# A change to a kernel

A Trainium2 kernel in raw Bass. Each change is traced through the code before it is run; then its result is given, and at the end why.

## The inputs

From the reference program:

~~~python
kernel_name = 'mk_seq_postln_d2_jaxref_r8_5dfd17'
~~~

The reference program's inputs, by name, type and shape:

~~~text
L0_attn_x: float32 [2, 1024, 128]
L0_attn_basis_q: float32 [32, 128]
L0_attn_phase_q: float32 [128, 32]
L0_attn_amp_q: float32 [128, 32]
L0_attn_basis_k: float32 [32, 128]
L0_attn_phase_k: float32 [128, 32]
L0_attn_amp_k: float32 [128, 32]
L0_attn_basis_v: float32 [32, 128]
L0_attn_phase_v: float32 [128, 32]
L0_attn_amp_v: float32 [128, 32]
L0_attn_basis_o: float32 [32, 128]
L0_attn_phase_o: float32 [128, 32]
L0_attn_amp_o: float32 [128, 32]
L0_ffn_router_w: float32 [128, 8]
L0_ffn_w1: float32 [8, 128, 512]
L0_ffn_b1: float32 [8, 512]
L0_ffn_w2: float32 [8, 512, 128]
L0_ffn_b2: float32 [8, 128]
L0_ffn_sw1: float32 [128, 512]
L0_ffn_sb1: float32 [512]
L0_ffn_sw2: float32 [512, 128]
L0_ffn_sb2: float32 [128]
L1_attn_W_in: float32 [128, 512]
L1_attn_conv_w: float32 [256, 1, 4]
L1_attn_conv_b: float32 [256]
L1_attn_W_x: float32 [256, 40]
L1_attn_W_dt: float32 [8, 256]
L1_attn_b_dt: float32 [256]
L1_attn_A_log: float32 [256, 16]
L1_attn_D: float32 [256]
L1_attn_W_out: float32 [256, 128]
L1_ffn_cn_w1: float32 [128, 128]
L1_ffn_cn_b1: float32 [128]
L1_ffn_cn_w2: float32 [128, 64]
L1_ffn_cn_b2: float32 [64]
L1_ffn_cn_w3: float32 [64, 32]
L1_ffn_cn_b3: float32 [32]
L1_ffn_cn_w4: float32 [32, 1]
L1_ffn_cn_b4: float32 [1]
L1_ffn_gc_w1: float32 [128, 64]
L1_ffn_gc_b1: float32 [64]
L1_ffn_gc_w2: float32 [64, 32]
L1_ffn_gc_b2: float32 [32]
L1_ffn_gc_w3: float32 [32, 1]
L1_ffn_gc_b3: float32 [1]
L1_ffn_adaptive_range: float32 [1]
~~~

## The kernel

This version passes the check below. Parts that the changes do not touch are left out, as marked.

~~~python
from contextlib import ExitStack
import concourse.bass as bass
from concourse import mybir
F32 = mybir.dt.float32
BF16 = mybir.dt.bfloat16
I32 = mybir.dt.int32
U32 = mybir.dt.uint32
ALU = mybir.AluOpType
ACT = mybir.ActivationFunctionType
AX = mybir.AxisListType.X
P = 128
B, L, C = 2, 1024, 128
NTOK = B * L
NT = NTOK // P
CH = 512
NCH = NTOK // CH
HEADS, HD, HARM = 16, 8, 32
UNITS = B * HEADS
ROWS = 9 * HD
KT = L // P
SCALE = HD ** -0.5
EPS = 1e-5
TWO_PI = 6.283185307179586
PI_HI = 6.28125
PI_MID = 0.0019350051879882812
PI_LO = TWO_PI - PI_HI - PI_MID
ROUND = 12582912.0
EXP, FF, CAP = 8, 512, 640
FT, ST = FF // P, CAP // P
SLOTS = EXP * CAP
SHARED_SCALE = 0.1
EXP_FLOOR = -87.3
GATE_EPS = 1.1920929e-07
DIN, ST_N, TAPS, RANK = 256, 16, 4, 8
DT = DIN // P
PER_B = DT * ST_N
CREDIT = 4
LOG_RATE_MAX = 80.0
CYCLES = 3
NET_LOADS = 22
NET_STEPS = 11
ARENA = 31 * 1024
B1_ROW, SB1_ROW, CONVB_ROW, BDT_ROW, D_ROW, CNB1_ROW, BROWS = 0, 32, 36, 38, 40, 42, 43
NPROB = 4
ITEMS, T_AT = 17, 4
MAXT_READ = 16 + T_AT + 1
LAST_READ = 16 + ITEMS + ITEMS * (UNITS - 2) + 1
class Chain:
    def __init__(self, eng, sem):
        self.eng, self.sem, self.n = eng, sem, 0
    def __call__(self, ins):
        self.mark(ins)
        self.wait()
    def mark(self, ins):
        ins.then_inc(self.sem, 1)
        self.n += 1
        return ins
    def wait(self):
        self.eng.wait_ge(self.sem, self.n)
def build(nc, a, out):
    ctx = ExitStack()
    with ctx:
        def sb(name, shape, dt=F32):
            return ctx.enter_context(nc.sbuf_tensor(name, shape, dt))
        def sem(name):
            return ctx.enter_context(nc.semaphore(name))
        def dram(name, shape, dt=F32):
            return nc.dram_tensor(name, shape, dt, kind="Internal").ap()
        pair = [ctx.enter_context(nc.psum_tensor(f"pair{i}", [P, 2 * CH], F32)) for i in range(4)]
# ... lines 70 to 73 left out
        head_out_d = dram("head_out_d", [UNITS, 2, HD + 1, L])
        slot_x_d = dram("slot_x_d", [SLOTS + NTOK, C + 1])
        picked_d = dram("picked_d", [2 * NTOK + SLOTS, C])
        brow = sb("brow", [BROWS, P])
        biasT = sb("biasT", [P, BROWS])
# ... lines 79 to 82 left out
        xres = xnum[:, :, 0:C]
        xT = sb("xT", [P, NTOK])
        wph = sb("wph", [P, 4, HARM])
        wam = sb("wam", [P, 4, HARM])
        wtmp = sb("wtmp", [P, 3, P])
        basis = sb("basis", [P, C])
# ... lines 89 to 91 left out
        AR = sb("arena", [P, ARENA])
        used = [0]
        def ar(nfloat):
            at = used[0]
            used[0] += nfloat
            assert used[0] <= ARENA, used[0]
            return AR[:, at:at + nfloat]
        q_split = ar(3 * NTOK // 2).bitcast(BF16).rearrange("p (a n) -> p a n", a=3)
        k_split = ar(3 * NTOK // 2).bitcast(BF16).rearrange("p (a n) -> p a n", a=3)
        resid = ar(NTOK).rearrange("p (c n) -> p c n", c=4)
        vtok = ar(NT * HEADS * HD).rearrange("p (b h k d) -> p b h k d", b=B, h=HEADS, k=KT)
        qbuf = ar(4 * L // 2).bitcast(BF16).rearrange("p (s n) -> p s n", s=4)
# ... lines 104 to 113 left out
        used[0] = 0
        o_par = ar(2 * NTOK).rearrange("p (s n) -> p s n", s=2)
        den = ar(2 * L // 4).rearrange("p (s n) -> p s n", s=2)
        onorm = ar(NTOK)
        used[0] = 7 * NTOK
        acc = ar(NTOK).rearrange("p (t c) -> p t c", t=NT)
        picked = ar(2 * NTOK).rearrange("p (w t c) -> p w t c", w=2, t=NT)
        used[0] = 0
        w1r = ar(2 * FF).rearrange("p (s f) -> p s f", s=2)
# ... lines 123 to 133 left out
        before = sb("before", [P, P], BF16)
# ... lines 135 to 139 left out
        R = {n: sb("r_" + n, [P, EXP, NT]) for n in ("lg", "ls", "ex", "gates", "t1", "t2")}
        RW = {n: sb("rw_" + n, [P, 2, EXP, NT]) for n in ("mask", "incl", "pos", "keep", "t")}
# ... lines 142 to 151 left out
        back_i = sb("back_i", [P, 2, ST], I32)
        used[0] = 0
        uu = ar(B * DT * L).rearrange("p (g n) -> p g n", g=B * DT)
        delta = ar(B * DT * L).rearrange("p (g n) -> p g n", g=B * DT)
        du = ar(B * DT * L).rearrange("p (g n) -> p g n", g=B * DT)
        gate = ar(B * DT * L).rearrange("p (g n) -> p g n", g=B * DT)
        bc_parts = ar(NTOK // 2).bitcast(BF16)
        low = xT[:, :]
        ring0 = used[0]
        dA = ar(2 * L).rearrange("p (s n) -> p s n", s=2)
        Bs = ar(2 * L).rearrange("p (s n) -> p s n", s=2)
        dBu = ar(2 * L).rearrange("p (s n) -> p s n", s=2)
        hh = ar(4 * L).rearrange("p (s n) -> p s n", s=4)
        used[0] = ring0
        sp_l = ar(4 * L).rearrange("p (s n) -> p s n", s=4)
        sp_w = ar(4 * L).rearrange("p (s n) -> p s n", s=4)
        bc_r = ar(NTOK)
        bc_p2 = ar(NTOK // 2).bitcast(BF16)
        used[0] = 0
        m1 = ar(NTOK).rearrange("p (c n) -> p c n", c=NCH)
        m2 = ar(2 * CH).rearrange("p (g n) -> p g n", g=2)
        m3 = ar(CH)
        tf = ar(NTOK).rearrange("p (c n) -> p c n", c=NCH)
        tw_in = ar(NTOK).rearrange("p (c n) -> p c n", c=NCH)
        cpl = ar(NTOK).rearrange("p (c n) -> p c n", c=NCH)
        prod = ar(NTOK).rearrange("p (c n) -> p c n", c=NCH)
        win = sb("win", [P, 2 * DIN])
        convw = sb("convw", [P, DT, TAPS])
        wx = sb("wx", [P, DT, RANK + 2 * ST_N])
        wx3 = sb("wx3", [P, DT, 104])
        wdt = sb("wdt", [P, DIN])
        alog = sb("alog", [P, DT, ST_N])
        wout = sb("wout", [P, DT, C])
        sel = sb("sel", [96, 2 * ST_N, P], BF16)
        cw1, cw2, cw3, cw4 = (sb(f"cw{j + 1}", [P, n]) for j, n in enumerate((P, P // 2, P // 4, 1)))
        cb2, cb3, cb4 = sb("cb2", [P, 1]), sb("cb3", [P, 1]), sb("cb4", [P, 1])
        gw = [sb(f"gw{j}", sh) for j, sh in ((1, [P, 64]), (2, [64, 32]), (3, [32, 1]))]
        gb1, gb2, gb3 = sb("gb1", [64, 1]), sb("gb2", [32, 1]), sb("gb3", [P, 1])
        w4b, gw3b = sb("w4b", [P, P]), sb("gw3b", [32, P])
        rng = sb("rng", [P, 1])
        sgn = sb("sgn", [P, 1])
        gmean = sb("gmean", [P, 2, B])
        g1, g2, gf = sb("g1", [64, B]), sb("g2", [32, B]), sb("gf", [P, B])
        c_in = sb("c_in", [P, 4, B])
        ln_stats = sb("ln_stats", [P, NT, 6])
        lnv = sb("lnv", [P, NT, 2])
        def one(tile, g):
            return tile[:, bass.ds(g, 1), :].rearrange("p o n -> p (o n)")
        S = {}
        def s_(name):
            if name not in S:
                S[name] = sem(name)
            return S[name]
        def ln_start(dve, v, ch, t0, n):
            for t in range(t0, t0 + n):
                ch.mark(v.bn_stats(ln_stats[:, t, :], xres[:, t, :]))
            ch.wait()
            for t in range(t0, t0 + n):
                ch.mark(v.bn_aggr(lnv[:, t, :], ln_stats[:, t, :]))
            ch.wait()
            v.tensor_scalar(lnv[:, t0:t0 + n, 1], lnv[:, t0:t0 + n, 1], EPS, None, ALU.add).then_inc(s_("ln_var"), 1)
        def ln_end(dve, v, ch, t0, n, count, ready):
            dve.wait_ge(s_("ln_sqrt"), count)
            ch(v.reciprocal(lnv[:, t0:t0 + n, 1], lnv[:, t0:t0 + n, 1]))
            for t in range(t0, t0 + n):
                last = v.tensor_scalar(xres[:, t, :], xres[:, t, :], lnv[:, t, 0:1], lnv[:, t, 1:2], ALU.subtract, ALU.mult)
                last.then_inc(s_(ready), 1)
        block = ctx.enter_context(nc.Block())
        @block.sync
        def _(sp):
            for j, n in enumerate("qkvo"):
                sp.dma_start(wph[:, j, :], a[f"L0_attn_phase_{n}"]).then_inc(s_("phase_loaded"), 16)
            for j, n in enumerate("qkvo"):
                sp.dma_start(wam[:, j, :], a[f"L0_attn_amp_{n}"]).then_inc(s_("amp_loaded"), 16)
            for row, n, src in ((B1_ROW, 32, a["L0_ffn_b1"].rearrange("e (f p) -> (e f) p", p=P)),
                                (SB1_ROW, 4, a["L0_ffn_sb1"].rearrange("(f p) -> f p", p=P)),
                                (CONVB_ROW, 2, a["L1_attn_conv_b"].rearrange("(f p) -> f p", p=P)),
                                (BDT_ROW, 2, a["L1_attn_b_dt"].rearrange("(f p) -> f p", p=P)),
                                (D_ROW, 2, a["L1_attn_D"].rearrange("(f p) -> f p", p=P)),
                                (CNB1_ROW, 1, a["L1_ffn_cn_b1"].rearrange("(f p) -> f p", p=P))):
                sp.dma_start(brow[row:row + n, :], src).then_inc(s_("brow_loaded"), 16)
            sp.dma_start(sw1[:, :], a["L0_ffn_sw1"]).then_inc(s_("ffn_loaded"), 16)
            sp.dma_start(sw2[:, :, :], a["L0_ffn_sw2"].rearrange("(f p) c -> p f c", p=P)).then_inc(s_("ffn_loaded"), 16)
            sp.dma_start(sb2[:, :], bass.AP(tensor=a["L0_ffn_sb2"].tensor, offset=0, ap=[[0, P], [1, C]]))\
                .then_inc(s_("ffn_loaded"), 16)
            sp.dma_start(b2all[:, :, :], bass.AP(tensor=a["L0_ffn_b2"].tensor, offset=0, ap=[[0, P], [C, EXP], [1, C]]))\
                .then_inc(s_("ffn_loaded"), 16)
            sp.dma_start(rw[:, :], a["L0_ffn_router_w"]).then_inc(s_("ffn_loaded"), 16)
            m, f = "L1_attn_", "L1_ffn_"
            for dst, src in ((win[:, :], a[m + "W_in"]),
                             (convw[:, :, :], bass.AP(tensor=a[m + "conv_w"].tensor, offset=0, ap=[[TAPS, P], [P * TAPS, DT], [1, TAPS]])),
                             (wx[:, :, :], a[m + "W_x"].rearrange("(t p) c -> p t c", p=P)),
                             (wdt[96:96 + RANK, :], a[m + "W_dt"]),
                             (alog[:, :, :], a[m + "A_log"].rearrange("(t p) c -> p t c", p=P)),
                             (wout[:, :, :], a[m + "W_out"].rearrange("(t p) c -> p t c", p=P))):
                sp.dma_start(dst, src).then_inc(s_("mixer_loaded"), 16)
            def column(t):
                return t.rearrange("(p o) -> p o", o=1)
            def everywhere(t):
                return bass.AP(tensor=t.tensor, offset=0, ap=[[0, P], [1, 1]])
# ... lines 252 to 261 left out
            def store_parts(b):
                for which, (split, dst) in enumerate(((q_split, q_parts_d), (k_split, k_parts_d))):
                    sp.wait_ge(s_("split_done"), 4 * b + 2 * which + 2)
                    own, other = ((3, 1), (1, 3))[which]
                    for k in range(3):
                        sp.dma_start(bass.AP(tensor=dst.tensor, offset=(b * HEADS * ROWS + other * k) * L,
                                             ap=[[9 * L, P], [own * L, 3], [1, L]]),
                                     split[:, :, b * L:(b + 1) * L]).then_inc(s_(f"parts_stored{b}"), 16)
# ... lines 270 to 272 left out
            def load_unit(u, slot):
                for buf, parts in ((qbuf, q_parts_d), (kbuf, k_parts_d)):
                    sp.dma_start(buf[0:ROWS, slot, :], bass.AP(tensor=parts.tensor, offset=u * ROWS * L, ap=[[L, ROWS], [1, L]]))\
                        .then_inc(s_(f"unit_loaded{slot}"), 16)
            def load_max(count, slot, m):
                sp.wait_ge(s_("ring_read"), count)
                sp.dma_start(qbuf[96:99, slot, :], mT[0:24, m, :]).then_inc(s_(f"max_loaded{slot}"), 16)
            def load_heads(u, n, loaded):
                row, b = (u % HEADS) * HD, u // HEADS
                for par in range(2):
                    src = bass.AP(tensor=head_out_d.tensor, offset=(u * 2 + par) * (HD + 1) * L,
                                  ap=[[2 * (HD + 1) * L, n], [L, HD], [1, L]])
                    sp.dma_start(o_par[row:row + n * HD, par, b * L:(b + 1) * L], src).then_inc(s_(loaded), 16)
            def load_dens(b, loaded):
                for par in range(2):
                    src = bass.AP(tensor=head_out_d.tensor, offset=((b * HEADS * 2 + par) * (HD + 1) + HD) * L,
                                  ap=[[L // 4, 4], [2 * (HD + 1) * L, HEADS], [1, L // 4]])
                    sp.dma_start(den[64 * b:64 * b + 64, par, :], src).then_inc(s_(loaded), 16)
            def store_head(u, s, pars=range(2)):
                sp.wait_ge(s_("pv_copied"), u + 2)
                for par in pars:
                    for qh in range(2):
                        g = 2 * par + qh
                        dst = bass.AP(tensor=head_out_d.tensor, offset=((u * 2 + par) * (HD + 1)) * L + qh * CH,
                                      ap=[[L, HD + 1], [1, CH]])
                        sp.dma_start(dst, pvs[32 * g:32 * g + HD + 1, s, :]).then_inc(s_(f"head_stored{s}"), 16)
# ... lines 299 to 310 left out
            for k in range(4):
                sp.dma_start(picked_d[k * (NTOK // 2):(k + 1) * (NTOK // 2), :].rearrange("(p r) c -> p (r c)", p=P),
                             zero[:, 0:NTOK // 2 // P * C]).then_inc(s_("rows_zeroed"), 16)
            sp.wait_ge(s_("parts_stored1"), 6 * 16)
            def unit(i, s, last):
                u = 4 * i + s
                if not (last and s > 0):
                    sp.wait_ge(s_("st_done"), KT * u + 1)
                    load_unit(u + 3, (s + 3) % 4)
                if not (last and s == 3):
                    load_max(LAST_READ if last and s == 2 else MAXT_READ + ITEMS * (u + 1), (s + 1) % 4, (s + 1) % 2)
                store_head(u, s % 2, range(1) if last and s == 3 else range(2))
                if last and s == 1:
                    for parity in range(2):
                        sp.wait_ge(s_(f"head_stored{parity}"), 4 * 16 * (UNITS // 2 - 2) + 16)
                    load_heads(HEADS, HEADS - 4, "o_loaded1")
# ... lines 327 to 339 left out
            def load_weights(e, s):
                sp.dma_start(w1r[:, s, :], bass.AP(tensor=a["L0_ffn_w1"].tensor, offset=e * C * FF, ap=[[FF, C], [1, FF]]))\
                    .then_inc(s_(f"expert_loaded{s}"), 16)
                sp.dma_start(w2r[:, s, :, :], bass.AP(tensor=a["L0_ffn_w2"].tensor, offset=e * FF * C,
                                                      ap=[[C, P], [P * C, FT], [1, C]])).then_inc(s_(f"expert_loaded{s}"), 16)
            def load_slots(e, s):
                sp.dma_start(xer[:, s, :, :], bass.AP(tensor=slot_x_d.tensor, offset=e * CAP * (C + 1),
                                                      ap=[[C + 1, P], [P * (C + 1), ST], [1, C + 1]]))\
                    .then_inc(s_(f"slots_loaded{s}"), 16)
# ... lines 349 to 354 left out
            def expert_io(i, s):
                e = 2 * i + s
                sp.wait_ge(s_("xeT_done"), e + 1)
                sp.wait_ge(s_("number_kept"), e + 1)
                load_slots(e + 2, s)
                sp.wait_ge(s_("ye_ready"), e + 2)
                load_weights(e + 2, s)
# ... lines 362 to 366 left out
            for gi in range(4):
                for w in range(2):
                    sp.dma_start(picked[:, w, 4 * gi:4 * gi + 4, :],
                                 picked_d[w * NTOK + gi * CH:w * NTOK + (gi + 1) * CH, :].rearrange("(t p) c -> p t c", p=P))\
                        .then_inc(s_(f"picked{gi}"), 16)
            def twist(i, c):
                for dst, src in ((0, 64), (32, 96), (64, 0), (96, 32)):
                    sp.dma_start(tw_in[dst:dst + 32, c, :], xT[src:src + 32, c * CH:(c + 1) * CH])\
                        .then_inc(s_(f"twisted{c}"), 16)
            with sp.Fori(0, CYCLES) as i:
                for c in range(NCH):
                    sp.wait_ge(s_("state_ready"), NCH * i + c + 1)
                    twist(i, c)
            for gi in range(4):
# ... lines 381 to 385 left out
        def _(pool):
            g = nc.gpsimd
            ch = Chain(pool, s_("pool_chain"))
            ch(g.memset(ident[:], 0.0))
            g.affine_select(out=ident[:], in_=ident[:], compare_op=ALU.not_equal, fill=1.0, base=0,
                            pattern=[[-1, P]], channel_multiplier=1).then_inc(s_("ident_ready"), 1)
            ch(g.memset(ident_b[:], 0.0))
            ch(g.affine_select(out=ident_b[:], in_=ident_b[:], compare_op=ALU.not_equal, fill=1.0, base=0,
                               pattern=[[-1, P]], channel_multiplier=1))
            ch(g.iota(xnum[:, :, C:C + 1].rearrange("p t o -> p (t o)"), pattern=[[P, NT]], base=1, channel_multiplier=1,
                      allow_small_or_imprecise_dtypes=True))
            ch(g.memset(qbuf[64:128, :, :], 0.0))
# ... lines 398 to 404 left out
            def stage_v(u, s):
                src = vtok[:, :, :, :, :].rearrange("p b h k d -> p (b h) k d")
                return g.tensor_copy(vst[:, s, :, 0:HD], src[:, bass.ds(u, 1), :, :].rearrange("p o k d -> p (o k) d"))
            def split_max(v, s, c):
                pool.wait_ge(s_("max_ready"), v + 1)
                c(g.tensor_tensor(mparts[:, s, 0:8], rowmax[:, s, :], neg1[:, :], ALU.mult))
                c(g.tensor_tensor(mneg[:, 1, :], rowmax[:, s, :], mparts[:, s, 0:8], ALU.add))
                c(g.tensor_tensor(mparts[:, s, 8:16], mneg[:, 1, :], neg1[:, :], ALU.mult))
                c(g.tensor_tensor(mneg[:, 2, :], mneg[:, 1, :], mparts[:, s, 8:16], ALU.add))
                g.tensor_tensor(mparts[:, s, 16:24], mneg[:, 2, :], neg1[:, :], ALU.mult)\
                    .then_inc(s_("max_split"), 1)
# ... lines 416 to 418 left out
            ch.wait()
            ch.mark(g.affine_select(out=before[:], in_=ones_b[:], compare_op=ALU.is_gt, fill=0.0, base=0,
                                    pattern=[[1, P]], channel_multiplier=-1))
            ch.mark(g.iota(rank[:], pattern=[[-1, EXP], [0, NT]], base=EXP, channel_multiplier=0,
                           allow_small_or_imprecise_dtypes=True))
            ch.mark(g.iota(first[:], pattern=[[CAP, EXP], [-P, NT]], base=-SLOTS, channel_multiplier=-1,
                           allow_small_or_imprecise_dtypes=True))
            ch.mark(g.iota(spill[:], pattern=[[P, NT]], base=SLOTS, channel_multiplier=1,
                           allow_small_or_imprecise_dtypes=True))
            ch.mark(g.iota(slot_n[:], pattern=[[0, EXP], [P, ST]], base=0, channel_multiplier=1,
                           allow_small_or_imprecise_dtypes=True))
            ch.mark(g.iota(vacant[:], pattern=[[CAP, EXP], [P, ST]], base=NTOK + 1, channel_multiplier=1,
                           allow_small_or_imprecise_dtypes=True))
            ch(g.memset(carry[:], 1.0))
# ... lines 433 to 449 left out
                def __init__(self, start):
                    self.start, self.n = start, 0
                def __call__(self, ins):
                    ins.then_inc(s_("pool_chain"), 1)
                    self.n += 1
                    pool.wait_ge(s_("pool_chain"), self.start + self.n)
# ... lines 456 to 458 left out
            def unit(i, s, last):
                u = 4 * i + s
                if not (last and s == 3):
                    pool.wait_ge(s_("probs_free"), NPROB + KT * u)
                    stage_v(u + 1, (s + 1) % 2).then_inc(s_("v_staged"), 1)
                if not (last and s > 1):
                    pool.wait_ge(s_("ring_full"), MAXT_READ + ITEMS * u)
                    split_max(u + 2, s % 2, At(base + 8 + 4 * u))
# ... lines 467 to 479 left out
            for w in range(2):
                pool.wait_ge(s_("slot_ready"), w + 1)
                for t in range(NT):
                    g.indirect_dma_start(out=slot_x_d[:, :], out_offset=bass.IndirectOffsetOnAxis(ap=slot_i[:, w, t:t + 1], axis=0),
                                         in_=xnum[:, t, :], in_offset=None).then_inc(s_("scattered"), 16)
            with pool.Fori(0, EXP // 2) as i:
                for s in range(2):
# ... lines 487 to 489 left out
                    for k in range(ST):
                        g.indirect_dma_start(out=picked_d[:, :],
                                             out_offset=bass.IndirectOffsetOnAxis(ap=back_i[:, s, k:k + 1], axis=0),
                                             in_=yer[:, s, k, :], in_offset=None).then_inc(s_(f"ye_stored{s}"), 16)
                    pool.wait_ge(s_(f"ye_stored{s}"), ST * 16 * (i + 1))
                    pool.sem_inc(s_("ye_left"), 1)
# ... lines 496 to 508 left out
            with pool.Fori(0, B) as bb:
                for n in range(ST_N):
                    for d in range(DT):
                        U = CREDIT + PER_B * bb + DT * n + d + 1
# ... lines 513 to 519 left out
        def _(act):
# ... lines 521 to 529 left out
            for c in range(0, NCH, 2):
                act.wait_ge(s_("xT_done"), c + 1)
                sc.copy(xT[:, c * CH:(c + 1) * CH], bank[c][:, :]).then_inc(s_("xT_copied_a"), 1)
            n = 0
            for b in range(B):
# ... lines 535 to 546 left out
            def exps(G, kt, w):
                act.wait_ge(s_("st_done"), G + 2)
                act.wait_ge(s_("probs_free"), G + 1)
                sc.activation(probs[:, kt % NPROB, :], st_pair[kt % 2][:, :], ACT.Exp, scale=SCALE)\
                    .then_inc(s_("exp_done"), 1)
# ... lines 552 to 574 left out
            for b in range(B):
# ... lines 576 to 578 left out
                for c in (2 * b, 2 * b + 1):
                    act.wait_ge(s_("x1T_done"), c + 1)
                    sc.copy(xT[:, c * CH:(c + 1) * CH], bank[c][:, :]).then_inc(s_("x1T_copied"), 1)
            act.wait_ge(s_("biasT_ready"), 1)
            act.wait_ge(s_("logits_shifted"), 1)
# ... lines 584 to 591 left out
            def expert_act(i, s):
                e = 2 * i + s
                act.wait_ge(s_("ye_done"), e + 1)
                for f in range(FT):
                    act.wait_ge(s_("up_done"), FT * e + f + 1)
                    sc.activation(hT[:, f, :].rearrange("p (h n) -> p h n", h=2),
                                  pair[1 + f % 2][:, :].rearrange("p (h n) -> p h n", h=2)[:, :, 0:CAP // 2],
                                  ACT.Silu, bias=biasT[:, bass.ds(FT * e + f, 1)]).then_inc(s_("up_act"), 1)
# ... lines 600 to 605 left out
            for c in range(NCH):
                act.wait_ge(s_("x2T_done"), c + 1)
                sc.copy(xT[:, c * CH:(c + 1) * CH], bank[c][:, :]).then_inc(s_("x2T_copied"), 1)
            def silu_u(q):
                act.wait_ge(s_("taps_done"), q + 1)
                sc.activation(uu[:, q, :], uu[:, q, :], ACT.Silu).then_inc(s_("u_ready"), 1)
# ... lines 612 to 645 left out
            with act.Fori(0, B) as bb:
                for n in range(ST_N):
                    U = CREDIT + PER_B * bb + DT * n + 1
# ... lines 649 to 659 left out
            for c in range(NCH):
                act.wait_ge(s_("x3T_done"), c + 1)
                sc.copy(xT[:, c * CH:(c + 1) * CH], bank[c][:, :]).then_inc(s_("state_ready"), 1)
            act.wait_ge(s_("net_loaded"), NET_LOADS * 16)
            act.wait_ge(s_("global_mm"), 1)
# ... lines 665 to 670 left out
            with act.Fori(0, CYCLES) as i:
# ... lines 672 to 680 left out
                for c in range(NCH):
                    act.wait_ge(s_("net_mm"), NET_STEPS * i + 7 + c + 1)
                    act.wait_ge(s_("state_ready"), NCH * i + c + 1)
                    sc.activation(tf[:, c, :], bank[c][:, :], ACT.Tanh, bias=cb4[:, :], scale=0.5).then_inc(s_("net_act"), 1)
            for gi in range(4):
                act.wait_ge(s_("ln_var"), 12 + gi + 1)
                sc.activation(lnv[:, 4 * gi:4 * gi + 4, 1], lnv[:, 4 * gi:4 * gi + 4, 1], ACT.Sqrt).then_inc(s_("ln_sqrt"), 1)
        @block.vector
        def _(dve):
            v = nc.vector
            ch = Chain(dve, s_("dve_chain"))
            dve.wait_ge(s_("phase_loaded"), 4 * 16)
            ph = wph[:, :, :].rearrange("p j h -> p (j h)")
            ch(v.tensor_scalar(wtmp[:, 1, :], ph, 1.0 / TWO_PI, 0.25, ALU.mult, ALU.add))
            ch(v.tensor_scalar(wtmp[:, 0, :], wtmp[:, 1, :], ROUND, None, ALU.add))
            ch(v.tensor_scalar(wtmp[:, 1, :], wtmp[:, 0, :], ROUND, None, ALU.subtract))
            ch(v.scalar_tensor_tensor(wtmp[:, 0, :], wtmp[:, 1, :], -PI_HI, ph, ALU.mult, ALU.add))
            ch(v.scalar_tensor_tensor(wtmp[:, 2, :], wtmp[:, 1, :], -PI_MID, wtmp[:, 0, :], ALU.mult, ALU.add))
            ch(v.scalar_tensor_tensor(wtmp[:, 0, :], wtmp[:, 1, :], -PI_LO, wtmp[:, 2, :], ALU.mult, ALU.add))
            ch(v.tensor_scalar(wtmp[:, 2, :], wtmp[:, 0, :], TWO_PI / 4, 3.1415925, ALU.add, ALU.min))
            v.tensor_scalar(wtmp[:, 0, :], wtmp[:, 2, :], -3.1415925, None, ALU.max).then_inc(s_("args_ready"), 1)
            for c in range(1, NCH, 2):
                dve.wait_ge(s_("xT_done"), c + 1)
                v.tensor_copy(xT[:, c * CH:(c + 1) * CH], bank[c][:, :]).then_inc(s_("xT_copied_v"), 1)
            dve.wait_ge(s_("sin_done"), 1)
            dve.wait_ge(s_("amp_loaded"), 4 * 16)
            v.tensor_tensor(wtmp[:, 2, :], wtmp[:, 1, :], wam[:, :, :].rearrange("p j h -> p (j h)"), ALU.mult)\
                .then_inc(s_("wcos_ready"), 1)
            dve.wait_ge(s_("wcosT_done"), 1)
            v.tensor_copy(wcosT[:], bank[4][:, 0:P]).then_inc(s_("wcosT_copied"), 1)
            dve.wait_ge(s_("weff_done"), 1)
            for j in range(4):
                v.tensor_copy(weff[:, j, :], bank[4 + j][:, 256:256 + C]).then_inc(s_("weff_copied"), 1)
            dve.wait_ge(s_("brow_done"), 1)
            v.tensor_copy(biasT[:, :], bank[5][:, 0:BROWS]).then_inc(s_("biasT_ready"), 1)
            n = 0
            for b in range(B):
                for w, split in ((0, q_split), (1, k_split)):
                    for c in (2 * b, 2 * b + 1):
                        dve.wait_ge(s_("part1_done"), n + 1)
                        if n >= 4:
                            dve.wait_ge(s_("split_done"), n - 3)
                        v.tensor_tensor(resid[:, n % 4, :], bank[4 * w + c][:, :], split[:, 0, c * CH:(c + 1) * CH],
                                        ALU.subtract).then_inc(s_("resid_done"), 1)
                        dve.wait_ge(s_("resid_done"), n + 1)
                        dve.wait_ge(s_("part2_done"), n + 1)
                        v.tensor_tensor(split[:, 2, c * CH:(c + 1) * CH], resid[:, n % 4, :],
                                        split[:, 1, c * CH:(c + 1) * CH], ALU.subtract).then_inc(s_("split_done"), 1)
                        n += 1
            def reduce_pass(v_unit, mslot, item0, maxT_slot):
                k = 0
                for n in range(16):
                    if n == T_AT and maxT_slot is not None:
                        dve.wait_ge(s_("ring_full"), item0 + k + 1)
                        v.tensor_copy(mT[0:24, maxT_slot, :], ring_bank[k % 3][0:24, 0:P]).then_inc(s_("ring_read"), 1)
# ... lines 736 to 742 left out
                v.tensor_tensor(rowmax[:, mslot, :], mx[:, mslot, :, 0], mx[:, mslot, :, 1], ALU.max)\
                    .then_inc(s_("max_ready"), 1)
            reduce_pass(0, 0, 0, None)
            reduce_pass(1, 1, 16, 0)
            def normalise(b, dens, spread_banks):
                rows, sl = slice(64 * b, 64 * b + 64), slice(b * L, (b + 1) * L)
                dve.wait_ge(s_(dens), (4, 2)[b] * 16)
                ch(v.tensor_tensor(den[rows, 0, :], den[rows, 0, :], den[rows, 1, :], ALU.add))
                v.reciprocal(den[rows, 1, :], den[rows, 0, :]).then_inc(s_("recip_ready"), 1)
                dve.wait_ge(s_(f"o_loaded{b}"), 4 * 16)
                ch(v.tensor_tensor(o_par[:, 0, sl], o_par[:, 0, sl], o_par[:, 1, sl], ALU.add))
                for h in range(2):
                    c = 2 * b + h
                    dve.wait_ge(s_("recip_spread"), c + 1)
                    v.tensor_tensor(onorm[:, c * CH:(c + 1) * CH], o_par[:, 0, c * CH:(c + 1) * CH], spread_banks[h],
                                    ALU.mult).then_inc(s_("onorm_ready"), 1)
            def project(b, out_banks):
                for h in range(2):
                    gi = 2 * b + h
                    dve.wait_ge(s_("attn_done"), gi + 1)
                    xg = xres[:, 4 * gi:4 * gi + 4, :]
                    ch(v.tensor_tensor(xg, xg, out_banks[h].rearrange("p (t c) -> p t c", t=4), ALU.add))
                    ln_start(dve, v, ch, 4 * gi, 4)
            def unit(i, s, last):
                u = 4 * i + s
                dve.wait_ge(s_(f"max_loaded{(s - 1) % 4}"), 16 * (i + (1 if s else 0)) + 16)
                if not (last and s >= 2):
                    reduce_pass(u + 2, s % 2, 33 + ITEMS * u, (s + 1) % 2)
                elif s == 2:
                    dve.wait_ge(s_("ring_full"), 33 + ITEMS * u + 1)
                    v.tensor_copy(mT[0:24, 1, :], ring_bank[0][0:24, 0:P]).then_inc(s_("ring_read"), 1)
                    normalise(0, "o_loaded0", bank[1:3])
                else:
                    project(0, bank[0:2])
# ... lines 777 to 800 left out
            def place(w):
# ... lines 802 to 808 left out
                if w == 0:
                    ch.mark(v.tensor_scalar(cap1[:, :], incl[:, 0, :, NT - 1], float(CAP), None, ALU.min))
                else:
                    ch(v.tensor_tensor(pos[:, 1], pos[:, 1], cap1[:, :].unsqueeze(2).to_broadcast([P, EXP, NT]), ALU.add))
# ... lines 813 to 817 left out
            place(0)
            ch(v.tensor_scalar(t2, ls, EXP_FLOOR, None, ALU.max))
            ch(v.scalar_tensor_tensor(t1, mask[:, 0], EXP_FLOOR, t2, ALU.mult, ALU.add))
            ch(v.reduce_max(rt[:, 2, :], et(t1), AX))
# ... lines 822 to 831 left out
            ch(v.tensor_tensor(second[:, :, :], slot_n[:, :, :], cap1[:, :].unsqueeze(2).to_broadcast([P, EXP, ST]), ALU.is_ge))
            ch(v.tensor_scalar(second[:, :, :], second[:, :, :], float(NTOK), -1.0, ALU.mult, ALU.add))
            wte = lambda ap: ap.rearrange("p w e t -> p w t e")
            for w in range(2):
                ch(v.tensor_tensor(tw[:, w], gates, keep[:, w], ALU.mult))
            ch(v.tensor_reduce(rt2[:, 3], wte(tw), AX, ALU.add))
            ch(v.tensor_tensor(rt[:, 0, :], rt2[:, 3, 0, :], rt2[:, 3, 1, :], ALU.add))
            ch(v.tensor_scalar(rt[:, 1, :], rt[:, 0, :], GATE_EPS, None, ALU.max))
            ch(v.reciprocal(rt[:, 2, :], rt[:, 1, :]))
            ch(v.tensor_tensor(rt2[:, 4], rt2[:, 3], rt[:, 2, :].unsqueeze(1).to_broadcast([P, 2, NT]), ALU.mult))
# ... lines 842 to 847 left out
            def copy_xeT(e, s, i, first):
                dve.wait_ge(s_("xeT_done"), e + 1)
                v.tensor_copy(xeT[:, s, :], pair[0][:, 0:CAP]).then_inc(s_("xeT_ready"), 1)
                dve.wait_ge(s_(f"slots_loaded{s}"), 16 * i + 16)
                if not first:
                    dve.wait_ge(s_("back_ready"), e)
                v.tensor_copy(number[:, s, :], xer[:, s, :, C:C + 1].rearrange("p t o -> p (t o)"))\
                    .then_inc(s_("number_kept"), 1)
# ... lines 856 to 893 left out
            for q in range(B * DT):
# ... lines 895 to 900 left out
                ins.then_inc(s_("taps_done"), 1)
            v.tensor_scalar(alog[:, :, :], alog[:, :, :], LOG_RATE_MAX, None, ALU.min).then_inc(s_("rate_step"), 1)
            dve.wait_ge(s_("rate_step"), 2)
            v.tensor_scalar(alog[:, :, :], alog[:, :, :], -1.0, None, ALU.mult).then_inc(s_("rate_step"), 1)
            for b in range(B):
                sl = slice(b * L, (b + 1) * L)
# ... lines 907 to 914 left out
            for q in range(B * DT):
# ... lines 916 to 918 left out
                dve.wait_ge(s_("sp_exp"), q + 1)
                v.tensor_scalar(sp_w[:, q, :], du[:, q, :], 1.0, None, ALU.add).then_inc(s_("sp_w_ready"), 1)
                dve.wait_ge(s_("sp_w_ready"), q + 1)
                v.scalar_tensor_tensor(du[:, q, :], sp_w[:, q, :], -1.0, du[:, q, :], ALU.add, ALU.subtract)\
# ... lines 923 to 933 left out
            with dve.Fori(0, B) as bb:
                for n in range(ST_N):
                    U = CREDIT + PER_B * bb + DT * n + 1
# ... lines 937 to 956 left out
            for gi in range(4):
                dve.wait_ge(s_("mixer_out"), gi + 1)
                xg = xres[:, 4 * gi:4 * gi + 4, :]
                ch(v.tensor_tensor(xg, xg, bank[gi][:, :].rearrange("p (t c) -> p t c", t=4), ALU.add))
                ln_start(dve, v, ch, 4 * gi, 4)
                if gi > 0:
                    ln_end(dve, v, ch, 4 * gi - 4, 4, 8 + gi, "x3_ready")
            ln_end(dve, v, ch, 12, 4, 12, "x3_ready")
            dve.wait_ge(s_("net_loaded"), NET_LOADS * 16)
            ch.mark(v.tensor_copy(gw3b[:, :], gw[2][:, 0:1].to_broadcast([32, P])))
            ch.mark(v.tensor_copy(w4b[:, :], cw4[:, 0:1].to_broadcast([P, P])))
            ch(v.tensor_scalar(cb4[:, :], cb4[:, :], 0.5, None, ALU.mult))
            ch(v.tensor_scalar(gb3[:, :], gb3[:, :], 0.5, None, ALU.mult))
            for b in range(B):
                dve.wait_ge(s_("state_ready"), 2 * b + 2)
                ch(v.tensor_reduce(gmean[:, 0, b:b + 1], xT[:, b * L:(b + 1) * L], AX, ALU.add))
            v.tensor_scalar(gmean[:, 1, :], gmean[:, 0, :], 1.0 / L, None, ALU.mult).then_inc(s_("mean_ready"), 1)
            dve.wait_ge(s_("global_act"), 3)
            ch(v.tensor_scalar(c_in[:, 0, :], gf[:, :], 0.7, None, ALU.mult))
            ch(v.tensor_scalar(c_in[:, 1, :], c_in[:, 0, :], rng[:, :], 0.1, ALU.mult, ALU.add))
            ch(v.tensor_scalar(c_in[:, 2, :], c_in[:, 1, :], sgn[:, :], None, ALU.mult))
            ch(v.tensor_scalar(c_in[:, 3, 0:1], rng[:, :], sgn[:, :], 0.3, ALU.mult, ALU.mult))
            with dve.Fori(0, CYCLES) as i:
                for c in range(NCH):
                    dve.wait_ge(s_("net_act"), NET_STEPS * i + 7 + c + 1)
                    v.tensor_scalar(cpl[:, c, :], tf[:, c, :], c_in[:, 3, 0:1], c_in[:, 2, c // 2:c // 2 + 1],
                                    ALU.mult, ALU.add).then_inc(s_("coupled"), 1)
                    dve.wait_ge(s_("coupled"), 2 * (NCH * i + c) + 1)
                    dve.wait_ge(s_(f"twisted{c}"), 64 * (i + 1))
                    v.tensor_tensor(prod[:, c, :], cpl[:, c, :], tw_in[:, c, :], ALU.mult).then_inc(s_("coupled"), 1)
                    dve.wait_ge(s_("coupled"), 2 * (NCH * i + c) + 2)
                    xc = xT[:, c * CH:(c + 1) * CH]
                    v.tensor_tensor(xc, xc, prod[:, c, :], ALU.add).then_inc(s_("state_ready"), 1)
            for gi in range(4):
                dve.wait_ge(s_("back_done"), gi + 1)
                xg = xres[:, 4 * gi:4 * gi + 4, :]
                ch(v.tensor_tensor(xg, xg, bank[gi][:, :].rearrange("p (t c) -> p t c", t=4), ALU.add))
                ln_start(dve, v, ch, 4 * gi, 4)
                if gi > 0:
                    ln_end(dve, v, ch, 4 * gi - 4, 4, 12 + gi, "x4_ready")
            ln_end(dve, v, ch, 12, 4, 16, "x4_ready")
        @block.tensor
        def _(pe):
            t = nc.tensor
            pe.wait_ge(s_("ident_ready"), 1)
            pe.wait_ge(s_("x_loaded"), 32)
            for c in range(NCH):
                for k in range(4):
                    last = t.transpose(bank[c][:, k * P:(k + 1) * P], xres[:, 4 * c + k, :], ident[:])
                last.then_inc(s_("xT_done"), 1)
            pe.wait_ge(s_("wcos_ready"), 1)
            t.transpose(bank[4][:, 0:P], wtmp[:, 2, :], ident[:]).then_inc(s_("wcosT_done"), 1)
            pe.wait_ge(s_("basis_loaded"), 4 * 16)
            pe.wait_ge(s_("wcosT_copied"), 1)
            for j in range(4):
                last = t.matmul(bank[4 + j][:, 256:256 + C], basis[32 * j:32 * j + 32, :], wcosT[32 * j:32 * j + 32, :],
                                start=True, stop=True)
# ... lines 1014 to 1020 left out
            for b in range(B):
                for w in range(2):
                    for c in (2 * b, 2 * b + 1):
                        t.matmul(bank[4 * w + c][:, :], weff[:, w, :], xT[:, c * CH:(c + 1) * CH], start=True, stop=True)\
                            .then_inc(s_("qk_done"), 1)
            for c in range(NCH):
                pe.wait_ge(s_("resid_done"), (2, 2, 6, 6)[c])
                for k in range(4):
                    tt = 4 * c + k
                    last = t.matmul(bank[c][:, k * P:(k + 1) * P], xT[:, tt * P:(tt + 1) * P], weff[:, 2, :],
                                    start=True, stop=True)
                last.then_inc(s_("v_done"), 1)
# ... lines 1033 to 1036 left out
            def ring_wait(item0, k):
                if isinstance(item0, int) and item0 == 0:
                    if k >= 3:
                        pe.wait_ge(s_("ring_read"), k - 2)
                else:
                    pe.wait_ge(s_("ring_read"), item0 + (k - 2 if k >= 3 else 0))
            def s_half(slot, n, item0, k):
                ring_wait(item0, k)
                t.matmul(ring_bank[k % 3], qbuf[0:96, slot, (n // 2) * P:(n // 2 + 1) * P],
                         kbuf[0:96, slot, (n % 2) * CH:(n % 2 + 1) * CH], start=True, stop=True).then_inc(s_("ring_full"), 1)
            def max_T(m, mslot, item0, k):
                pe.wait_ge(s_("max_split"), m + 1)
                ring_wait(item0, k)
                t.matmul(ring_bank[k % 3][0:24, 0:P], mparts[:, mslot, :], ident_b[:], start=True, stop=True)\
                    .then_inc(s_("ring_full"), 1)
            def st_half(slot, kt, h):
                return t.matmul(st_pair[kt % 2][:, h * CH:(h + 1) * CH], kbuf[0:99, slot, kt * P:(kt + 1) * P],
                                qbuf[0:99, slot, h * CH:(h + 1) * CH], start=True, stop=True)
            def score_pass(v, slot, item0, maxT_slot):
                k = 0
                pe.wait_ge(s_(f"unit_loaded{slot}"), 32)
                for n in range(16):
                    if n == T_AT and maxT_slot is not None:
                        max_T(v - 1, maxT_slot, item0, k)
                        k += 1
                    s_half(slot, n, item0, k)
                    k += 1
            pe.wait_ge(s_("qk_cleared"), 1)
            score_pass(0, 0, 0, None)
            score_pass(1, 1, 16, 0)
            pe.wait_ge(s_("max_loaded0"), 16 + 16)
# ... lines 1068 to 1071 left out
            def spread_recip(b, banks):
                pe.wait_ge(s_("recip_ready"), b + 1)
                pe.wait_ge(s_("constants_ready"), 1)
                for h in range(2):
                    for k in range(2):
                        last = t.matmul(banks[h][:, k * (L // 4):(k + 1) * (L // 4)],
                                        expand[64 * b:64 * b + 64, 4 * b + 2 * h + k, :], den[64 * b:64 * b + 64, 1, :],
                                        start=True, stop=True)
                    last.then_inc(s_("recip_spread"), 1)
            def project(c, dst):
                pe.wait_ge(s_("onorm_ready"), c + 1)
                for k in range(4):
                    last = t.matmul(dst[:, k * P:(k + 1) * P], onorm[:, (4 * c + k) * P:(4 * c + k + 1) * P],
                                    weff[:, 3, :], start=True, stop=True)
                last.then_inc(s_("attn_done"), 1)
# ... lines 1087 to 1133 left out
            def x1_T(c):
                pe.wait_ge(s_("x1_ready"), 4 * c + 4)
                for k in range(4):
                    last = t.transpose(bank[c][:, k * P:(k + 1) * P], xres[:, 4 * c + k, :], ident[:])
                last.then_inc(s_("x1T_done"), 1)
            def logits(c):
                pe.wait_ge(s_("x1T_copied"), c + 1)
                for tt in range(4 * c, 4 * c + 4):
                    last = t.matmul(bank[4][:, tt * EXP:(tt + 1) * EXP], xT[:, tt * P:(tt + 1) * P], rw[:, :],
                                    start=True, stop=True)
                return last
# ... lines 1145 to 1157 left out
            def shared_up(c):
                for f in range(FT):
                    if c > 0:
                        pe.wait_ge(s_("shared_act"), (c - 1) * FT + f + 1)
                    t.matmul(bank[f][:, :], sw1[:, f * P:(f + 1) * P], xT[:, c * CH:(c + 1) * CH], start=True, stop=True)\
                        .then_inc(s_("shared_up"), 1)
            def shared_down(c):
                pe.wait_ge(s_("shared_act"), (c + 1) * FT)
                for k in range(4):
                    for f in range(FT):
                        last = t.matmul(bank[4 + c][:, k * C:(k + 1) * C], hsT[:, c % 2, f, k * P:(k + 1) * P], sw2[:, f, :],
                                        start=f == 0, stop=f == FT - 1)
                last.then_inc(s_("shared_down"), 1)
            def places(w):
                pe.wait_ge(s_("mask_ready"), w + 1)
                mb = mask_b[:, w].rearrange("p e t -> p (e t)")
                t.matmul(bank[5 + 2 * w][:, 0:EXP * NT], before[:, :], mb, start=True, stop=True)
                t.matmul(bank[5 + 2 * w][:, EXP * NT:2 * EXP * NT], ones_b[:, :], mb, start=True, stop=True)\
                    .then_inc(s_("places_done"), 1)
# ... lines 1177 to 1186 left out
            def slots_T(s, count):
                pe.wait_ge(s_(f"slots_loaded{s}"), count)
                for k in range(ST):
                    last = t.transpose(pair[0][:, k * P:(k + 1) * P], xer[:, s, k, 0:C], ident[:])
                last.then_inc(s_("xeT_done"), 1)
# ... lines 1192 to 1265 left out
                def spread(row, dst, h):
                    return t.matmul(dst[:, h * CH:(h + 1) * CH], sel[:, row, :],
                                    bc_parts[0:96, bass.ds(bb * L + h * CH, CH)], start=True, stop=True)
                def spread_b(n):
                    pe.wait_ge(s_("b_copied"), CREDIT + ST_N * bb + n)
                    for h in range(2):
                        ins = spread(n, pair[0], h)
                    ins.then_inc(s_("b_ready"), 1)
                def add_y(n):
                    for d in range(DT):
                        pe.wait_ge(s_("hc_ready"), CREDIT + PER_B * bb + DT * n + d + 1)
                        for h in range(2):
                            ins = t.matmul(pair[2 + d][:, h * CH:(h + 1) * CH], ident[:], hh[:, DT * (n % 2) + d, h * CH:(h + 1) * CH],
                                           start=n == 0, stop=n == ST_N - 1)
                        ins.then_inc(s_("y_added"), 1)
# ... lines 1281 to 1314 left out
            with pe.Fori(0, CYCLES) as i:
                for c in range(NCH):
                    pe.wait_ge(s_("state_ready"), NCH * i + c + 1)
                    t.matmul(bank[c][:, :], cw1[:, :], xT[:, c * CH:(c + 1) * CH], start=True, stop=True)\
                        .then_inc(s_("net_mm"), 1)
# ... lines 1320 to 1337 left out
            for c in range(NCH):
                pe.wait_ge(s_("state_ready"), NCH * CYCLES + c + 1)
                for k in range(4):
                    last = t.transpose(bank[c][:, k * P:(k + 1) * P], xT[:, c * CH + k * P:c * CH + (k + 1) * P], ident[:])
                last.then_inc(s_("back_done"), 1)
_INS = ["L0_attn_x"] + [f"L0_attn_{w}_{j}" for j in "qkvo" for w in ("basis", "phase", "amp")]
# ... lines 1344 to 1347 left out
_OUTS = [((B, L, C), "float32")]
def kernel(**inputs):
# ... lines 1350 to 1354 left out
    a = {n: nc.dram_tensor(f"in_{n}", arrays[f"in_{n}"].shape, mybir.dt.from_np(arrays[f"in_{n}"].dtype),
                           kind="ExternalInput").ap() for n in _INS}
    shape, dtype = _OUTS[0]
    out = nc.dram_tensor("out_0", shape, mybir.dt.from_np(np.dtype(dtype)), kind="ExternalOutput").ap()
# ... lines 1359 to 1362 left out
~~~

## The check

Each version is built for the chip and then run in the instruction-level simulator with its race detector on. The run must end, and the outputs must be finite and agree with the reference within bounds. A version can fail by a data race, a semaphore race, a deadlock, NaN or inf, wrong values, a read of memory that it has not written, or a refusal by the build. The simulator fills memory that was never written with NaN and refuses most reads of bytes that still belong to an earlier tile.

## Change 1, to the kernel above

~~~diff
--- before.py
+++ after.py
@@ -173,7 +173,7 @@
         m3 = ar(CH)
         tf = ar(NTOK).rearrange("p (c n) -> p c n", c=NCH)
         tw_in = ar(NTOK).rearrange("p (c n) -> p c n", c=NCH)
-        cpl = ar(NTOK).rearrange("p (c n) -> p c n", c=NCH)
+        base = ar(NTOK).rearrange("p (c n) -> p c n", c=NCH)
         prod = ar(NTOK).rearrange("p (c n) -> p c n", c=NCH)
         win = sb("win", [P, 2 * DIN])
         convw = sb("convw", [P, DT, TAPS])
@@ -222,7 +222,7 @@
             for j, n in enumerate("qkvo"):
                 sp.dma_start(wph[:, j, :], a[f"L0_attn_phase_{n}"]).then_inc(s_("phase_loaded"), 16)
             for j, n in enumerate("qkvo"):
-                sp.dma_start(wam[:, j, :], a[f"L0_attn_amp_{n}"]).then_inc(s_("amp_loaded"), 16)
+                sp.dma_start(wam[:, j, :], a[f"L0_attn_amp_{n}"]).then_inc(s_("phase_loaded"), 16)
             for row, n, src in ((B1_ROW, 32, a["L0_ffn_b1"].rearrange("e (f p) -> (e f) p", p=P)),
                                 (SB1_ROW, 4, a["L0_ffn_sb1"].rearrange("(f p) -> f p", p=P)),
                                 (CONVB_ROW, 2, a["L1_attn_conv_b"].rearrange("(f p) -> f p", p=P)),
@@ -703,7 +703,7 @@
                 dve.wait_ge(s_("xT_done"), c + 1)
                 v.tensor_copy(xT[:, c * CH:(c + 1) * CH], bank[c][:, :]).then_inc(s_("xT_copied_v"), 1)
             dve.wait_ge(s_("sin_done"), 1)
-            dve.wait_ge(s_("amp_loaded"), 4 * 16)
+            dve.wait_ge(s_("phase_loaded"), 8 * 16)
             v.tensor_tensor(wtmp[:, 2, :], wtmp[:, 1, :], wam[:, :, :].rearrange("p j h -> p (j h)"), ALU.mult)\
                 .then_inc(s_("wcos_ready"), 1)
             dve.wait_ge(s_("wcosT_done"), 1)
@@ -978,15 +978,20 @@
             ch(v.tensor_scalar(c_in[:, 3, 0:1], rng[:, :], sgn[:, :], 0.3, ALU.mult, ALU.mult))
             with dve.Fori(0, CYCLES) as i:
                 for c in range(NCH):
+                    dve.wait_ge(s_(f"twisted{c}"), 64 * (i + 1))
+                    dve.wait_ge(s_("state_ready"), NCH * (i + 1))
+                    xc = xT[:, c * CH:(c + 1) * CH]
+                    v.scalar_tensor_tensor(base[:, c, :], tw_in[:, c, :], c_in[:, 2, c // 2:c // 2 + 1], xc,
+                                           ALU.mult, ALU.add).then_inc(s_("base_ready"), 1)
+                    v.tensor_scalar(tw_in[:, c, :], tw_in[:, c, :], c_in[:, 3, 0:1], None, ALU.mult)\
+                        .then_inc(s_("base_ready"), 1)
+                for c in range(NCH):
                     dve.wait_ge(s_("net_act"), NET_STEPS * i + 7 + c + 1)
-                    v.tensor_scalar(cpl[:, c, :], tf[:, c, :], c_in[:, 3, 0:1], c_in[:, 2, c // 2:c // 2 + 1],
-                                    ALU.mult, ALU.add).then_inc(s_("coupled"), 1)
-                    dve.wait_ge(s_("coupled"), 2 * (NCH * i + c) + 1)
-                    dve.wait_ge(s_(f"twisted{c}"), 64 * (i + 1))
-                    v.tensor_tensor(prod[:, c, :], cpl[:, c, :], tw_in[:, c, :], ALU.mult).then_inc(s_("coupled"), 1)
-                    dve.wait_ge(s_("coupled"), 2 * (NCH * i + c) + 2)
-                    xc = xT[:, c * CH:(c + 1) * CH]
-                    v.tensor_tensor(xc, xc, prod[:, c, :], ALU.add).then_inc(s_("state_ready"), 1)
+                    dve.wait_ge(s_("base_ready"), 2 * (NCH * i + c) + 2)
+                    v.tensor_tensor(prod[:, c, :], tf[:, c, :], tw_in[:, c, :], ALU.mult).then_inc(s_("prod_ready"), 1)
+                    dve.wait_ge(s_("prod_ready"), NCH * i + c + 1)
+                    v.tensor_tensor(xT[:, c * CH:(c + 1) * CH], base[:, c, :], prod[:, c, :], ALU.add)\
+                        .then_inc(s_("state_ready"), 1)
             for gi in range(4):
                 dve.wait_ge(s_("back_done"), gi + 1)
                 xg = xres[:, 4 * gi:4 * gi + 4, :]
~~~

### Trace

1. The hunks, in order.
- Arena: `cpl` becomes `base`, with the same 2048 floats per partition in the same place.
- SP: the four `wam` loads now increment `phase_loaded` instead of `amp_loaded`.
- DVE prologue: the wait before the `wam` read becomes `phase_loaded` at 8*16 = 128.
- DVE cycle loop: a first pass over `c` writes `base[:, c]` and scales `tw_in[:, c]` in place, both on `base_ready`. A second pass writes `prod` (`prod_ready`) and then `xT` (`state_ready`). `coupled` disappears.

2. Arena placement. Floats before `base` are m1 2048, m2 1024, m3 512, tf 2048 and tw_in 2048, so `base` is 7680 to 9728. In the mixer layout this overlaps `delta` (4096 to 8192) and `du` (8192 to 12288). `base` is now written before `net_act`, earlier than `cpl` was. Is the mixer finished by then? The first write follows `dve.wait_ge(s_("state_ready"), NCH * (i + 1))`. At i=0 this needs four ScalarE copies, each behind `x3T_done`, which lies behind the third layer norm. That norm follows the `mixer_out` waits on DVE. The printed chain closes the early write. The Pool code has its own use of the name `base`, whose assignment is in left-out lines; nothing printed shows a clash.

3. Semaphore population of `phase_loaded`. The printed SP loops issue eight DMAs back to back with no wait between them: four into `wph[:, j, :]`, then four into `wam[:, j, :]`. Each adds 16, for a total of 128. The later wait at 128 needs every increment, so the `wam` read in the `wtmp[:, 2, :]` product is covered.

4. The earlier wait is unchanged: `dve.wait_ge(s_("phase_loaded"), 4 * 16)`, followed by the read of all of `ph = wph[:, :, :]`. Before the change only four DMAs fed that semaphore, so 64 meant all of `wph`. Now 64 is half of 128. Can it be met without the fourth phase load? Yes: q, k and v phases give 48, and the q amplitude gives another 16. Partial engine increments of several amplitude loads can fill the count too.

5. Does issue on one SP queue close that? The Trainium skill's DMA page says completion is not FIFO per issuing engine, and that with two DMAs in flight on one semaphore a threshold can pass on the later DMA's engine completions while the earlier one has not fully landed. There is no wait on SP between `wph` and `wam` loads, so all eight may be in flight. The 64 wait can therefore be met by different sets of increments, and `wph[:, 3, :]` may be unwritten when DVE reads it. The order is open in the first DVE instructions of the kernel.

6. One possible counterexample is in the base code: `head_stored{parity}` is waited at 4*16*14+16 = 912, a value below the total of the stores issued by then. Those stores wait for `pv_copied`, and the lines that free `pvs` are left out, so an ordering through that buffer's reuse may exist. Nothing comparable stands between the phase and amplitude loads, whose destinations are fresh. The finding of step 5 remains.

7. Cycle loop, i=0. Twists wait for `state_ready` 1, 2, 3, 4, all supplied by ScalarE. DVE waits `twisted0` at 64 and `state_ready` at 4, both reachable without any DVE update of this trip. The first pass brings `base_ready` to 8. The second pass waits for 2, 4, 6, 8, then `prod_ready` 1 to 4, and takes `state_ready` to 8.

8. Middle trip i=1: `twisted{c}` at 128, `state_ready` at 8, `base_ready` waits 10 to 16 and `prod_ready` 5 to 8. Last trip i=2: `twisted{c}` at 192, `state_ready` at 12, `base_ready` to 24, `prod_ready` to 12 and `state_ready` to 16. The final PE wait is NCH*CYCLES+c+1 = 13 to 16. No cycle of waits forms.

9. Reuse in the cycles. `base` at i=1 is overwritten after `state_ready` 8, which requires every i=0 add that read it. `prod[:, c]` is rewritten behind the same wait. SP overwrites `tw_in[:, c]` at i=1 after `state_ready` 4+c+1. That increment comes from the add that waited on `prod_ready`, so the product has read the scaled `tw_in`. The twist's reads of `xT` are complete before the add writes, through `twisted{c}`. PE's read of `xT[c]` is behind `net_mm` and `net_act`.

10. Same-engine pair inside the first pass: `scalar_tensor_tensor` reads `tw_in[:, c]` and the next `tensor_scalar` overwrites it with no wait. Is this a hazard? The Trainium skill describes the Vector queue as strict FIFO and says the next op does not start until the pipe empties; its warning concerns read after write. An earlier read is consumed before the later op writes. A strict detector could still object, so some risk remains here, lower than that of step 5.

11. Operands and arithmetic. The new `scalar_tensor_tensor` takes two fp32 SBUF tensors and one [P, 1] SBUF scalar, all starting at partition 0. `c_in` was completed through `ch`. The old result is x + (tf*c3 + c2)*tw; the new one is (tw*c2 + x) + tf*(tw*c3), equal up to rounding. Two semaphores vanish and two appear.

12. Weighing. The cycle rewrite holds by its waits, with the unguarded in-place scale as its weak place. The merged load semaphore is the first fault met: the 64 threshold no longer identifies the phase loads. Its consequence is also an unordered read of `wph`, but the root is a wait that different increments can meet. The forecast is a semaphore race, with some uncertainty over how strictly same-queue DMA increments are judged.

Verdict before the run: it fails with a semaphore race (chance of passing: 20 in 100).

### Result

The version failed with a semaphore race.

~~~text
SemaphoreRace: DVE (I-2227) waits for semaphore $100 phase_loaded >= 64, which can be met by SP (I-52) (incremented it to 16), SP (I-53) (incremented it to 32), SP (I-54) (incremented it to 48), SP (I-55) (incremented it to 64) and also by SP (I-56) (incremented it to 80), SP (I-57) (incremented it to 96), SP (I-58) (incremented it to 112), SP (I-59) (incremented it to 128): on hardware the wait may pass after either.
~~~

## Trying a fix

Steps 4 and 5 found it: DVE (I-2227) waits for phase_loaded >= 64, which SP (I-52) to (I-55) or the merged amplitude loads (I-56) to (I-59) can fill. The first wait must count all eight loads, 128; that keeps the shared semaphore.

~~~diff
--- before.py
+++ after.py
@@ -690,5 +690,5 @@
             v = nc.vector
             ch = Chain(dve, s_("dve_chain"))
-            dve.wait_ge(s_("phase_loaded"), 4 * 16)
+            dve.wait_ge(s_("phase_loaded"), 8 * 16)
             ph = wph[:, :, :].rearrange("p j h -> p (j h)")
             ch(v.tensor_scalar(wtmp[:, 1, :], ph, 1.0 / TWO_PI, 0.25, ALU.mult, ALU.add))
~~~

Eight loads of 16 give exactly 128, so no subset can meet the first wait, and all of wph and wam have landed behind it. SP issues the eight without a wait, so no deadlock arises; the later wait at 128 is already met. The remaining risk is the in-place scale of tw_in directly after its read on the same engine, and any user of amp_loaded in left-out lines, which is unlikely. Chance of passing: 84 in 100.

The patched version passed the check.

The run confirms that a wait counting all eight loads removes the race, and no left-out wait on `amp_loaded` held the run up; the patched version was not run on a chip. It cures the fault but orders more than needed: the phase arithmetic now also waits for `wam`, which it does not read, and the later wait at `8 * 16` becomes redundant. Returning the amplitude loads and their wait to `amp_loaded` would keep that overlap.

## Why change 1 failed

A wait for at least a count identifies particular loads where each increment that it does not count is ordered after the wait, or after the increments that it counted. The Trainium skill's DMA page says that completion is not FIFO per issuing engine, so issue order on SP does not supply that order. Before the change, the phase loads had a semaphore of their own, and the wait counted all of its increments. On a chip the `ph` read could take unlanded bytes of `wph`; harm is possible there (not run).

The trace in hindsight. Steps 4 and 5 decided it: 3*16 + 16 = 64 and 8*16 = 128 hold, as do the 912 of step 6 and the cycle counts 24, 12 and 16 of step 8. Step 6 leans on left-out lines and says so. Step 2 says so only of Pool's name `base`; its "printed chain" is not wholly printed, since the PE lines that signal `x3T_done` and the lines that increment `mixer_out` are left out. Step 10's doubt, the in-place scale of `tw_in` straight after its read, stands unchanged in the patched version, so the check accepts it; that pass does not show the chip side. Step 10's ground is too broad: the Vector page adds that a next op that is not held starts before the pipe empties, and by its model the scale is not held, since the operands of both ops start in the same quadrant. Step 12's doubt, how strictly DMA increments of one queue are judged, is settled by the message: same-queue issue does not order them.

To carry over. When DMA loads are moved onto a semaphore that already has a wait, recount every wait on it, the earlier partial ones too. A threshold below the total of loads in flight together does not identify which loads have landed.
